# Edge-conditioned graph convolution layers with node feature normalisation

A Trainium2 kernel in raw Bass, and a series of changes to it. Each change is traced through the code, then its result is given.

The kernel runs several graph layers over edges held in groups of 25 tiles of 128 edges. For each group the tensor engine selects ten tiles of source rows by one-hot matmuls into the `p_sel` PSUM banks and the Pool queue gathers the other fifteen, while the vector engine multiplies the rows by edge features and builds the target one-hots. The tensor engine then sums blocks into `p_z`, the scalar engine copies each finished round into `z`, and `transpose_round`, `copy_transposed`, `messages_of` and `add_quad` carry it through `zT` and `p_agg` into `agg`. All engines are hand-ordered by counting semaphores, several of which start with a credit. The normalisation between layers rewrites the node table for the next pass.

## The inputs

The reference program's inputs, by name, type and shape:

~~~text
x: float32 [12500, 16]
src: int32 [400000]
dst: int32 [400000]
edge_attr_8: float32 [400000, 8]
L0_gnn_edge_w: float32 [3, 8, 256]
L0_gnn_edge_b: float32 [3, 256]
L0_gnn_root_w: float32 [3, 16, 16]
L0_gnn_root_b: float32 [3, 16]
L0_gnn_bn_gamma: float32 [2, 16]
L0_gnn_bn_beta: float32 [2, 16]
L0_gnn_pred_w: float32 [16, 16]
L0_gnn_pred_b: float32 [16]
~~~

## The kernel

This version passes the check below. Parts that the changes do not touch are left out, as marked.

~~~python
from contextlib import ExitStack
import concourse.bass as bass
from concourse import mybir
P = 128
ALU = mybir.AluOpType
ACT = mybir.ActivationFunctionType
AX_X = mybir.AxisListType.X
F32 = mybir.dt.float32
F32R = mybir.dt.float32r
I16 = mybir.dt.int16
I32 = mybir.dt.int32
U8 = mybir.dt.uint8
TILES = 25
RUN = 5
BLOCKS = TILES // RUN
PICKED = 10
FETCHED = TILES - PICKED
FOLD = 4
FOLD_BITS = 2
BANKS = 5
SLOTS = 5
PAIR = 2
GANG = 4
SPAN = 100
SHIFTS = 4
QUAD = 4
PARTS = (slice(0, 5), slice(5, 10))
HALF = 5
KEYS = 3
TURNS = 3
BREATH = 7
TRIPLE = 3
WIN = 32
FAR_WIN = 112
NODE_P = 125
ROOM = 4
SUB = 4
EPS = 1e-5
CREDIT = SLOTS
def gnn_kernel(nc, x, src, dst, edge_attr, edge_w, edge_b, root_w, root_b, gamma, beta, pred_w, pred_b, out):
    N, D = x.shape
    E, F = edge_attr.shape
    L = edge_w.shape[0]
    FD = F * D
    GE = P * TILES
    G = E // GE
    BODIES = G // SLOTS
    PER = N // NODE_P
    CHUNKS = PER // SUB
    CN = NODE_P * SUB
    NB = G * BLOCKS
    R = -(-NB // GANG)
    QROUNDS = QUAD * BLOCKS // GANG
    FAR = -(-N // FAR_WIN)
    assert E == G * GE and G == BODIES * SLOTS and FD == P and D * (F + 1) <= 512
    assert GANG * WIN == P and QROUNDS * SPAN <= 512 and FETCHED % RUN == PICKED % RUN == 0 and NB == BLOCKS * G
    assert N == NODE_P * PER and PER == CHUNKS * SUB and CHUNKS % SLOTS == 0 and CN <= 512
    FINE = -(-N // (P * FOLD))
    SELW = FINE * D
    assert SELW <= 512
    table = nc.dram_tensor("node_table", [N, D], F32, kind="Internal").ap()
    keys = nc.dram_tensor("edge_keys", [G * PICKED, P], I16, kind="Internal").ap()
    def blocks_of(a, tail=""):
        return a.rearrange(f"(n p j) {tail} -> n p j {tail}", p=P, j=RUN)
    src_b, dst_b, ea_b = blocks_of(src), blocks_of(dst), blocks_of(edge_attr, "f")
    with ExitStack() as ctx:
        def sb(name, shape, dt=F32):
            return ctx.enter_context(nc.sbuf_tensor(name, shape, dt))
        def ps(name, shape):
            return ctx.enter_context(nc.psum_tensor(name, shape, F32))
        def sem(name):
            return ctx.enter_context(nc.semaphore(name))
        idx = [sb(f"idx{u}", [P, FETCHED], I32) for u in range(SLOTS)]
        ea = [sb(f"ea{u}", [P, TILES, F]) for u in range(SLOTS)]
        WIDTH = D + FD
        TAKEN = slice(FETCHED, TILES)
# ... lines 77 to 81 left out
        x_far = xbig[:, 0:RUN * WIDTH].rearrange("p (a b) -> p a b", b=WIDTH)
        hot = [sb(f"hot{i}", [P, TILES, WIN]) for i in range(PAIR)]
        h_room = sb("h_room", [P, ROOM * SUB * NODE_P])
        xg = [sb(f"xg{u}", [P, TILES, D]) for u in range(SLOTS)]
# ... lines 86 to 95 left out
        NODES = FOLD * SELW
# ... lines 97 to 99 left out
        base_i = sb("base_i", [P, R], I32)
        base_f = sb("base_f", [P, R * GANG])
        slide = sb("slide", [P, R])
        merge = [sb(f"merge{i}", [P, SPAN]) for i in range(SHIFTS)]
        far_i = sb("far_i", [P, 1], I32)
        GP = G * PICKED
        USED = max(PER * D, NODES)
# ... lines 107 to 113 left out
        low_at = max(USED + NB * RUN, 2 * NODES)
        assert N + WIN < 1 << 15 and low_at + 3 * R * GANG <= TRIPLE * TILES * WIDTH
        dst_at = xbig[:, USED:USED + NB * RUN].rearrange("p (n j) -> p n j", j=RUN)
        low_p = xbig[:, low_at:low_at + NB]
        below_f = xbig[:, low_at:low_at + R * GANG]
        low_d = xbig[0:G, low_at + R * GANG:low_at + R * GANG + NB]
        apart_f = xbig[:, low_at + 2 * R * GANG:low_at + 3 * R * GANG]
        agg = sb("agg", [D, N + FAR_WIN])
        x_nm = xbig[0:NODE_P, 0:PER * D].rearrange("p (m d) -> p m d", d=D)
        stage = [h_room[0:NODE_P, u * SUB * D:(u + 1) * SUB * D].rearrange("p (a b) -> p a b", b=D)
# ... lines 124 to 144 left out
        z = [sb(f"z{i}", [P, D + FD]) for i in range(PAIR)]
        zT = sb("zT", [P, QROUNDS, SPAN])
        zxT = sb("zxT", [D, QROUNDS, SPAN])
        low_c = sb("low_c", [G, BLOCKS])
        ones = sb("ones", [P, P])
        far_p = sb("far_p", [P, 1])
        far_a = sb("far_a", [P, 1])
        ln_m = sb("ln_m", [NODE_P, PER])
        ln_v = sb("ln_v", [NODE_P, PER])
        ln_r = sb("ln_r", [NODE_P, PER])
        bn_s = sb("bn_s", [D, CHUNKS, 6])
        bn_m = sb("bn_m", [D, 2])
        bn_d = sb("bn_d", [D, 1])
        bn_r = sb("bn_r", [D, 1])
        bn_a = sb("bn_a", [D, 1])
        bn_t = sb("bn_t", [D, 1])
        bn_b = sb("bn_b", [D, 1])
        bn_diag = sb("bn_diag", [D, 2 * D])
        far_idx, far_ea, far_rel = (
            distance[i][:].rearrange("p a b -> p (a b)").bitcast(dt)[:, 0:n]
            for i, dt, n in ((0, I32, RUN), (1, F32, RUN * F), (2, F32, RUN)))
        far_ea = far_ea.rearrange("p (j f) -> p j f", f=F)
        far_hot = spread[:].rearrange("p a b c -> p (a b c)")[:, 0:RUN * FAR_WIN].rearrange("p (j w) -> p j w", w=FAR_WIN)
        far_z = z[0][0:FAR_WIN, :]
        far_zT = sb("far_zT", [P, FAR_WIN])
        far_zxT = sb("far_zxT", [D, FAR_WIN])
        far_col = sb("far_col", [P, 1])
        far_col_i = sb("far_col_i", [P, 1], I32)
        bank = [ps(f"bank{i}", [P, 512]) for i in range(8)]
        QUADS = -(-G // QUAD)
        p_z = [bank[i][:, 0:D + FD] for i in range(PAIR)]
        p_zT, p_zxT = bank[2][:, 0:SPAN], bank[2][0:D, SPAN:2 * SPAN]
        p_agg = [bank[2][q % GANG * WIN:q % GANG * WIN + D, q // GANG * SPAN:(q // GANG + 1) * SPAN]
                 for q in range(QROUNDS)]
        p_far, p_far_agg = bank[0][0:FAR_WIN, 0:D + FD], bank[1][0:D, 0:FAR_WIN]
        p_farT, p_farxT = bank[2][:, 0:FAR_WIN], bank[2][0:D, FAR_WIN:2 * FAR_WIN]
        p_sel = [bank[3 + i][:, 0:SELW] for i in range(BANKS)]
        p_t = [bank[i][0:NODE_P, 0:SUB * D].rearrange("p (m d) -> p m d", d=D) for i in range(TURNS)]
        WIDE = TILES * F
        p_norm = bank[6][0:NODE_P, 0:2 * D]
        p_r = [bank[i][0:D, 0:CN].rearrange("d (m p) -> d m p", m=SUB) for i in range(TURNS, 2 * TURNS)]
        p_root = [bank[TURNS + i // GANG][i % GANG * WIN:i % GANG * WIN + D, 0:CN].rearrange("d (m p) -> d m p", m=SUB)
                  for i in range(2 * GANG)]
        s_const = sem("const_loaded")
        s_dst = sem("dst_loaded")
        s_iota = sem("iota_done")
        s_v = sem("vector_step")
        s_base = sem("base_step")
        s_baseT = sem("base_step_of_tensor")
        s_flag = sem("flag_ready")
        s_ident = sem("ident_ready")
        s_var = sem("variance_ready")
        s_std = sem("std_ready")
        s_rows = sem("rows_ready")
        s_table = sem("table_written")
        s_w = sem("weights_set")
        s_stats = sem("chunk_stats")
        s_bn = sem("norm_ready")
        s_first = sem("chunk_in_agg")
        s_stage = sem("chunk_staged")
        s_chT = sem("chunk_transposed")
        s_hT = sem("chunk_normed")
        s_root = sem("chunk_products")
        s_sum = sem("layer_summed")
        s_diag = sem("norm_on_diagonals")
        s_norm = sem("norm_spread")
        s_node = sem("chunk_done")
        s_idx = [sem(f"edges_loaded{u}") for u in range(SLOTS)]
        s_gath = [sem(f"gathered{u}") for u in range(SLOTS)]
        s_src = sem("picked_sources_loaded")
        s_keyf = sem("keys_in_float")
        s_keyT = sem("keys_transposed")
        s_key16 = sem("keys_in_int16")
        s_keyd = sem("keys_written")
        s_key = [sem(f"keys_loaded{u}") for u in range(SLOTS)]
        s_nload = sem("nodes_loaded")
        s_tail = sem("tail_cleared")
        s_split = sem("upper_parts_ready")
        s_nodes = sem("nodes_split")
        s_dist = sem("distances_ready")
        s_low = sem("low_onehot_ready")
        s_pick = sem("tile_picked")
        s_taken = sem("pick_taken")
        s_mask = sem("masks_ready")
        s_xg = sem("picks_summed")
        s_xc = sem("rows_copied")
        s_hot = sem("onehot_ready")
        s_prod = sem("products_ready")
        s_seg = sem("segments_summed")
        s_merge = sem("merge_onehot_ready")
        s_z = sem("round_copied")
        s_T = sem("sums_transposed")
        s_zT = sem("transposed_copied")
        s_mm = sem("messages_ready")
        s_add = sem("messages_added")
        s_x = sem("x_loaded")
        s_out = sem("output_written")
        s_mark = sem("wait_passed")
        s_fgo = sem("far_group_begun")
        s_fload = sem("far_edges_loaded")
        s_fgath = sem("far_gathered")
        s_fprod = sem("far_products_ready")
        s_fv = sem("far_vector_step")
        s_fhot = sem("far_onehot_ready")
        s_fseg = sem("far_segments_summed")
        s_fz = sem("far_sums_copied")
        s_fT = sem("far_sums_transposed")
        s_fzT = sem("far_transposed_copied")
        s_fmm = sem("far_messages_ready")
        s_fadd = sem("far_messages_added")
        block = ctx.enter_context(nc.Block())
        def chunk_of(c):
            return agg[:, 0:N].rearrange("d (p m) -> d m p", m=PER)[:, bass.ds(c * SUB, SUB), :]
        def run_of(c):
            return agg[:, c * CN:(c + 1) * CN].rearrange("d (m p) -> d m p", m=SUB)
        def bodies(eng):
            for b in range(BODIES):
                yield b, b == 0, b == BODIES - 1
        def node_chunks(eng, n0):
            for c in range(CHUNKS):
                yield c, c % SLOTS, n0 + c
        def rounds_done(g):
            return R if g == G - 1 else BLOCKS * (g + 1) // GANG
        def rounds_of(g):
            return range(rounds_done(g - 1) if g else 0, rounds_done(g))
        def quad_rounds(q):
            return range(q * QROUNDS, min((q + 1) * QROUNDS, R))
        def landed(eng, layer, g):
            eng.wait_ge(s_gath[g % SLOTS], (layer * BODIES + g // SLOTS + 1) * 16 * FETCHED)
        def ends_quad(g):
            return g % QUAD == QUAD - 1 or g == G - 1
        def apart(eng):
            eng.sem_inc(s_mark, 1)
        def farthest(eng):
            eng.wait_ge(s_flag, 1)
            return eng.value_load(far_i[0:1, 0:1], min_val=0, max_val=N + WIN)
        @block.sync
        def _(sp):
# ... lines 283 to 289 left out
            sp.dma_start(pw[:], pred_w).then_inc(s_const, 16)
            sp.dma_start(pb[:], pred_b[None, :].to_broadcast([NODE_P, D])).then_inc(s_const, 16)
            def write_table(layer):
                sp.wait_ge(s_rows, layer + 1)
                sp.dma_start(table.rearrange("(p m) d -> p m d", m=PER), rows).then_inc(s_table, 16)
                sp.wait_ge(s_table, layer * 16 + 16)
                sp.wait_ge(s_tail, layer + 1)
                whole = N // P
                by_block = table[0:whole * P, :].rearrange("(m p) d -> p m d", p=P)
                for k in range(FOLD):
                    count = len(range(k, whole, FOLD))
                    sp.dma_start(nodes_raw[:, k, 0:count, :], by_block[:, k::FOLD, :]).then_inc(s_nload, 16)
                sp.dma_start(nodes_raw[0:N - whole * P, whole % FOLD, whole // FOLD, :],
                             table[whole * P:N, :]).then_inc(s_nload, 16)
            def load_far(layer):
                with sp.Fori(0, NB) as n:
                    sp.wait_ge(s_fgo, layer * NB + n + 1)
                    sp.dma_start(far_idx, src_b[bass.ds(n, 1), :, :].rearrange("n p j -> (n p) j")).then_inc(s_fload, 16)
                    sp.dma_start(far_ea, ea_b[bass.ds(n, 1), :, :, :].rearrange("n p j f -> (n p) j f")
                                 ).then_inc(s_fload, 16)
            def load_edges(layer, b, u):
                sp.wait_ge(s_prod, layer * G + b * SLOTS + (u + 1))
                n = (b * SLOTS + u) * BLOCKS
                sp.dma_start(idx[u][:].rearrange("p (a j) -> p a j", j=RUN),
                             src_b[n:n + FETCHED // RUN, :, :].rearrange("a p j -> p a j")).then_inc(s_idx[u], 16)
                sp.dma_start(ea[u][:].rearrange("p (a j) f -> p a (j f)", j=RUN),
                             ea_b[n:n + BLOCKS, :, :, :].rearrange("a p j f -> p a (j f)")).then_inc(s_idx[u], 16)
            def load_keys(layer, b, u):
                sp.wait_ge(s_keyd, 16)
                sp.wait_ge(s_low, (layer * G + b * SLOTS) * 2 + (2 * u + 2 * CREDIT - 2))
                sp.dma_start(
                    key[u % KEYS][:].rearrange("p t e -> p (t e)"),
                    keys[bass.ds((b * SLOTS + u) * PICKED, PICKED), :].rearrange("(a t) e -> a (t e)", a=1)
                    .to_broadcast([P, PICKED * P])).then_inc(s_key[u], 16)
            AHEAD = 2
            def load_others(layer):
                for u in range(AHEAD, SLOTS):
                    load_keys(layer, 0, u)
                for b in range(1, BODIES):
                    for u in range(SLOTS):
                        load_edges(layer, b, u)
                        load_keys(layer, b, u)
                far = farthest(sp)
                with sp.If(far > WIN - 1):
                    load_far(layer)
                sp.sem_inc(s_mark, 1)
# ... lines 336 to 361 left out
            def gather_far(layer):
                with pool.Fori(0, NB) as n:
                    pool.wait_ge(s_fload, (layer * NB + n) * 32 + 32)
                    apart(pool)
                    for j in range(RUN):
                        pool.indirect_dma_start(
                            out=x_far[:, j, 0:D], out_offset=None, in_=table[:, :],
                            in_offset=bass.IndirectOffsetOnAxis(ap=far_idx[:, j:j + 1], axis=0),
                        ).then_inc(s_fgath, 16)
# ... lines 371 to 392 left out
        def _(dve):
            steps = [0]
            def step(ins):
                steps[0] += 1
                ins.then_inc(s_v, 1)
                dve.wait_ge(s_v, steps[0])
# ... lines 399 to 403 left out
            def clear_tail():
                nc.vector.memset(nodes_raw[:, :, N // (P * FOLD):FINE, :], 0.0).then_inc(s_tail, 1)
# ... lines 406 to 416 left out
            step(nc.vector.tensor_copy(row[:], row_i[:]))
            nc.vector.tensor_scalar(ident[:], col[:], row[:, 0:1], None, ALU.is_equal).then_inc(s_ident, 1)
            dve.wait_ge(s_x, 16)
            step(nc.vector.tensor_reduce(ln_m[:], x_nm, AX_X, ALU.add))
# ... lines 421 to 431 left out
            clear_tail()
            nc.vector.tensor_scalar(rows, rows, 0.0, None, ALU.max).then_inc(s_rows, 1)
            dve.wait_ge(s_src, 32)
            step(nc.vector.tensor_scalar(src_int, src_pick, 7 + FOLD_BITS, None, ALU.logical_shift_right))
# ... lines 436 to 438 left out
            for c in range(PICKED):
                dve.wait_ge(s_keyT, c + 1)
                nc.vector.tensor_copy(key16[:, c, :], bank[c % 2][0:G, 0:P]).then_inc(s_key16, 1)
            dve.wait_ge(s_dst, 32)
            step(nc.vector.tensor_copy(dst_at, dst_at.bitcast(I32)))
# ... lines 444 to 476 left out
            def set_weights(layer):
                nc.vector.tensor_copy(w_now[:], w_all[:, bass.ds(layer, 1), :].rearrange("p l o -> p (l o)"))
                nc.vector.tensor_copy(eb_now[:], eb_all[:, bass.ds(layer, 1), :].rearrange("p l o -> p (l o)"))
                nc.vector.tensor_copy(rw_now[:], rw_all[:, bass.ds(layer, 1), :].rearrange("p l o -> p (l o)")
                                      ).then_inc(s_w, 1)
            def root_sums(layer):
                for c, u, n in node_chunks(dve, layer * 2 * CHUNKS):
                    dve.wait_ge(s_root, n + (1 + CREDIT))
                    nc.vector.tensor_scalar(run_of(c), p_root[c % len(p_root)], rb_all[:, bass.ds(layer, 1)], None,
                                            ALU.add).then_inc(s_node, 1)
                dve.wait_ge(s_node, (layer * 2 + 1) * CHUNKS + CREDIT)
                apart(dve)
            def segments_far(layer):
                with dve.Fori(0, NB) as n:
# ... lines 491 to 493 left out
                    nc.vector.tensor_scalar(far_rel, dst_rel[:, bass.ds(n, 1), :].rearrange("p n j -> p (n j)"),
                                            float(FAR_WIN - WIN), None, ALU.add).then_inc(s_fv, 1)
                    nc.vector.tensor_scalar(far_col[:], base_f[:, bass.ds(n, 1)], float(WIN - FAR_WIN), None,
                                            ALU.add).then_inc(s_fv, 1)
# ... lines 498 to 500 left out
                    with dve.Fori(0, FAR) as w:
                        m = m0 * FAR + w
                        dve.wait_ge(s_fv, done + w * 3 + 2)
                        nc.vector.tensor_scalar(far_rel, far_rel, -float(FAR_WIN), None, ALU.add).then_inc(s_fv, 1)
                        nc.vector.tensor_scalar(far_col[:], far_col[:], float(FAR_WIN), float(N), ALU.add,
                                                ALU.min).then_inc(s_fv, 1)
# ... lines 507 to 517 left out
            def onehots(buf, rel):
                _, tiles, wide = buf.shape
                return nc.vector.tensor_tensor(
                    buf, col[:, 0:wide].unsqueeze(1).to_broadcast([P, tiles, wide]),
                    rel.unsqueeze(2).to_broadcast([P, tiles, wide]), ALU.is_equal)
            def products(buf, rows_of, features):
                tiles = buf.shape[1]
                xj = rows_of.unsqueeze(2).to_broadcast([P, tiles, F, D])
                ef = features.unsqueeze(3).to_broadcast([P, tiles, F, D])
                return nc.vector.tensor_tensor(
                    buf[:, :, D:D + FD].rearrange("p j (f d) -> p j f d", d=D), xj, ef, ALU.mult)
            def split_nodes(layer):
                dve.wait_ge(s_keyd, 16)
                dve.wait_ge(s_nload, (layer + 1) * (16 * (FOLD + 1)))
                nc.vector.tensor_scalar(nodes_cut.bitcast(I32), nodes_raw.bitcast(I32), -(1 << 12), None,
                                        ALU.bitwise_and).then_inc(s_split, 1)
                dve.wait_ge(s_split, layer + 1)
                upper, lower = (nodes[i][:].rearrange("p k d f -> p k f d") for i in (1, 0))
                nc.vector.tensor_copy(upper, nodes_cut)
                nc.vector.tensor_tensor(lower, nodes_raw, nodes_cut, ALU.subtract).then_inc(s_nodes, 1)
                dve.wait_ge(s_nodes, layer + 1)
            def compare_targets(layer, b, u):
                k = layer * G + b * SLOTS + u
                dve.wait_ge(s_seg, k + CREDIT - 1)
                n = (b * SLOTS + u) * BLOCKS
                onehots(hot[k % PAIR][:], dst_rel[:, n:n + BLOCKS, :].rearrange("p n j -> p (n j)")).then_inc(s_hot, 1)
            def set_masks(layer, b, u):
                k = layer * G + b * SLOTS + u
                g = b * SLOTS + u
                dve.wait_ge(s_taken, k * PICKED)
                nc.vector.tensor_tensor(
                    mask[k % PAIR][:], col[:, 0:FINE].unsqueeze(1).to_broadcast([P, PICKED, FINE]),
                    fine[:, g * PICKED:(g + 1) * PICKED].unsqueeze(2).to_broadcast([P, PICKED, FINE]),
                    ALU.is_equal).then_inc(s_mask, 1)
            def take_picks(layer, b, u, half):
# ... lines 553 to 556 left out
                for t in range(t0, t1):
                    dve.wait_ge(s_pick, k * PICKED + t + (1 + PICKED))
                    nc.vector.tensor_tensor(
                        spread[:, t - t0, :, :],
                        mask[k % PAIR][:, t, :].unsqueeze(1).to_broadcast([P, D, FINE]),
                        p_sel[t % BANKS].rearrange("p (d f) -> p d f", d=D), ALU.mult).then_inc(s_taken, 1)
                dve.wait_ge(s_taken, k * PICKED + (t1 + PICKED))
                nc.vector.tensor_reduce(xg[u % SLOTS][:, FETCHED + t0:FETCHED + t1, :],
                                        spread[:, 0:t1 - t0, :, :], AX_X, ALU.add).then_inc(s_xg, 1)
            def multiply_picked(layer, b, u):
                k = layer * G + b * SLOTS + u
                dve.wait_ge(s_idx[u], (layer * BODIES + b) * 32 + 32)
                dve.wait_ge(s_xg, k * 2 + 2)
                dve.wait_ge(s_seg, k + CREDIT - 2)
                products(xw[k % TRIPLE][:, TAKEN, :], xg[u][:, TAKEN, :], ea[u][:, TAKEN, :])
            def multiply_fetched(layer, b, u):
                k = layer * G + b * SLOTS + u
                landed(dve, layer, b * SLOTS + u)
                here = slice(0, FETCHED)
                products(xw[k % TRIPLE][:, here, :], xg[u][:, here, :],
                         ea[u][:, here, :]).then_inc(s_prod, 1)
            def set_merges(layer, g):
                for r in rounds_of(g):
                    n = layer * R + r
                    if n >= SHIFTS:
                        dve.wait_ge(s_T, n - SHIFTS + 1)
                    nc.vector.tensor_scalar(merge[r % SHIFTS][:], col[:, 0:SPAN], slide[:, r:r + 1], None,
                                            ALU.is_equal).then_inc(s_merge, 1)
            def add_quad(layer, q):
                rounds = quad_rounds(q)
                bases = [dve.value_load(base_i[0:1, r:r + 1], min_val=0, max_val=N - 1) for r in rounds]
                dve.wait_ge(s_mm, layer * QUADS + q + 1)
                for r, base in zip(rounds, bases):
                    here = agg[:, bass.ds(base, SPAN)]
                    dve.wait_ge(s_add, layer * R + r + CREDIT)
                    nc.vector.tensor_tensor(here, here, p_agg[r % QROUNDS], ALU.add).then_inc(s_add, 1)
            def segments(layer):
                set_masks(layer, 0, 0)
# ... lines 595 to 612 left out
                add_quad(layer, QUADS - 1)
                dve.wait_ge(s_add, layer * R + (R + CREDIT))
                apart(dve)
                far = farthest(dve)
# ... lines 617 to 624 left out
            BN_STEPS = 6
            for layer in range(L - 1):
                segments(layer)
                taken = [0]
                def link(ins):
                    taken[0] += 1
                    ins.then_inc(s_v, 1)
                    dve.wait_ge(s_v, layer * BN_STEPS + (steps[0] + taken[0]))
# ... lines 633 to 646 left out
                nc.vector.tensor_scalar(bn_diag[:, 0:D], ident[0:D, 0:D], bn_a[:], None, ALU.mult)
                nc.vector.tensor_scalar(bn_diag[:, D:2 * D], ident[0:D, 0:D], bn_b[:], None,
                                        ALU.mult).then_inc(s_diag, 1)
                set_weights(layer + 1)
                dve.wait_ge(s_norm, layer + 1)
                dve.wait_ge(s_node, (layer * 2 + 2) * CHUNKS + CREDIT)
                apart(dve)
                scale, shift = (p_norm[:, i * D:(i + 1) * D].unsqueeze(1).to_broadcast([NODE_P, PER, D])
# ... lines 655 to 657 left out
                assert taken[0] == BN_STEPS
                nc.vector.tensor_scalar(rows, rows, 0.0, None, ALU.max).then_inc(s_rows, 1)
                compare_targets(layer + 1, 0, 0)
                root_sums(layer + 1)
# ... lines 662 to 665 left out
            for c, u, n in node_chunks(dve, (2 * L - 1) * CHUNKS):
                dve.wait_ge(s_root, n + (1 + CREDIT))
                nc.vector.tensor_tensor(rows[:, bass.ds(c * SUB, SUB), :], p_t[u % TURNS],
                                        x_nm[:, bass.ds(c * SUB, SUB), :], ALU.add).then_inc(s_node, 1)
            dve.wait_ge(s_node, 2 * L * CHUNKS + CREDIT)
            nc.vector.tensor_tensor(rows, rows, pb[:].unsqueeze(1).to_broadcast([NODE_P, PER, D]),
                                    ALU.add).then_inc(s_rows, 1)
        @block.scalar
        def _(act):
# ... lines 675 to 695 left out
            def normed(number, function=ACT.Relu, chunk=run_of, **norm):
                for c, u, n in node_chunks(act, number * CHUNKS):
                    act.wait_ge(s_root, n + 1)
                    nc.scalar.activation(hT[u][:], chunk(c), function, **norm).then_inc(s_hT, 1)
            normed(0)
            def copy_rounds(layer, g):
                for r in rounds_of(g):
                    n = layer * R + r
                    act.wait_ge(s_seg, layer * G + g + (1 + CREDIT))
                    if n >= PAIR:
                        act.wait_ge(s_T, n - PAIR + 1)
                    nc.scalar.activation(z[r % PAIR][:], p_z[r % PAIR], ACT.Copy).then_inc(s_z, 1)
            def copy_transposed(layer, g):
                for r in rounds_of(g):
                    if r % QROUNDS == 0 and layer + r:
                        act.wait_ge(s_mm, layer * QUADS + r // QROUNDS)
                    act.wait_ge(s_T, layer * R + r + 1)
                    nc.scalar.activation(zT[:, r % QROUNDS, :], p_zT, ACT.Copy)
                    nc.scalar.activation(zxT[:, r % QROUNDS, :], p_zxT, ACT.Copy).then_inc(s_zT, 1)
            def copy_segments_far(layer):
                with act.Fori(0, NB) as n:
                    with act.Fori(0, FAR) as w:
                        m = (layer * NB + n) * FAR + w
                        act.wait_ge(s_fseg, m + 1)
                        nc.scalar.activation(far_z, p_far, ACT.Copy).then_inc(s_fz, 1)
                        act.wait_ge(s_fT, m + 1)
                        nc.scalar.activation(far_zT[:], p_farT, ACT.Copy)
                        nc.scalar.activation(far_zxT[:], p_farxT, ACT.Copy).then_inc(s_fzT, 1)
            def compare_keys(layer, b, u, half, between=None):
                body = layer * BODIES + b + u // SLOTS
                k = layer * G + b * SLOTS + u
                u = u % SLOTS
                tiles = PARTS[half]
                act.wait_ge(s_key[u], body * 16 + 16)
                act.wait_ge(s_pick, k * PICKED + tiles.stop)
                before = k * (4 * FOLD) + half * 2 * FOLD
                act.wait_ge(s_dist, before + 1)
                for f in range(FOLD):
                    nc.scalar.activation(distance[f][:, 0:tiles.stop - tiles.start, :], key[u % KEYS][:, tiles, :], ACT.Abs,
                                         bias=low_id[:, f:f + 1]).then_inc(s_dist, 1)
                if between is not None:
                    copy_rounds(layer, between)
                for f in range(FOLD):
                    act.wait_ge(s_dist, before + f + 2)
                    nc.scalar.activation(low_hot[:, f, tiles, :], distance[f][:, 0:tiles.stop - tiles.start, :], ACT.Relu,
                                                bias=one[:], scale=-1.0).then_inc(s_dist, 1)
                act.wait_ge(s_dist, before + 2 * FOLD + 1)
                act.sem_inc(s_low, 1)
            def copy_picked_rows(layer, b, u):
                k = layer * G + b * SLOTS + u
                act.wait_ge(s_xg, k * 2 + 2)
                act.wait_ge(s_seg, k + CREDIT - 2)
                nc.scalar.activation(xw[k % TRIPLE][:, TAKEN, 0:D], xg[u][:, TAKEN, :], ACT.Copy).then_inc(s_xc, 1)
            def copy_fetched_rows(layer, b, u):
                k = layer * G + b * SLOTS + u
                landed(act, layer, b * SLOTS + u)
                nc.scalar.activation(xw[k % TRIPLE][:, 0:FETCHED, 0:D], xg[u][:, 0:FETCHED, :],
                                     ACT.Copy).then_inc(s_xc, 1)
            def copy_segments(layer):
                for u, half in ((0, 0), (0, 1), (1, 0), (1, 1)):
                    compare_keys(layer, 0, u, half)
                for b, first, last in bodies(act):
                    for u in range(SLOTS):
                        g = b * SLOTS + u
                        copy_picked_rows(layer, b, u)
                        copy_fetched_rows(layer, b, u)
                        if g:
                            copy_transposed(layer, g - 1)
                        if not (last and u >= SLOTS - 2):
                            compare_keys(layer, b, u + 2, 0)
                            compare_keys(layer, b, u + 2, 1, between=g)
                        else:
                            copy_rounds(layer, g)
                copy_transposed(layer, G - 1)
                far = farthest(act)
                with act.If(far > WIN - 1):
                    copy_segments_far(layer)
                act.sem_inc(s_mark, 1)
            for layer in range(L - 1):
                copy_segments(layer)
                for c, u, n in node_chunks(act, (layer * 2 + 1) * CHUNKS):
                    act.wait_ge(s_root, n + (1 + CREDIT))
                    nc.scalar.activation(rows[:, bass.ds(c * SUB, SUB), :], p_t[u % TURNS], ACT.Copy).then_inc(s_node, 1)
                act.wait_ge(s_var, layer + 2)
                nc.scalar.activation(bn_d[:], bn_m[:, 1:2], ACT.Sqrt, bias=eps[0:D, :]).then_inc(s_std, 1)
                act.wait_ge(s_bn, layer + 1)
                normed(layer * 2 + 2, bias=bn_b[:], scale=bn_a[:])
            copy_segments(L - 1)
            act.wait_ge(s_bn, L)
            normed(2 * L - 1, chunk=chunk_of)
        @block.tensor
        def _(pe):
            for _ in range(PICKED):
                pe.sem_inc(s_pick, 1)
            for _ in range(CREDIT):
                pe.sem_inc(s_root, 1)
                pe.sem_inc(s_seg, 1)
            pe.wait_ge(s_ident, 1)
            pe.wait_ge(s_keyf, 1)
            flat = key_f.rearrange("p g j -> p (g j)")
            for c in range(PICKED):
                if c >= 2:
                    pe.wait_ge(s_key16, c - 1)
                nc.tensor.transpose(bank[c % 2][0:G, 0:P], flat[:, c * G:(c + 1) * G], ident[:]).then_inc(s_keyT, 1)
            def find_bases():
                pe.wait_ge(s_key16, PICKED)
                pe.wait_ge(s_base, 1)
                for c in range(BLOCKS):
                    to = bank[0][0:G, c * P:(c + 1) * P] if c < GANG else bank[2][0:G, 0:P]
                    last = nc.tensor.transpose(to, low_p[:, c * G:(c + 1) * G], ident[:])
                last.then_inc(s_baseT, 1)
                pe.wait_ge(s_base, 2)
                nc.tensor.matmul(bank[1][:, 0:GANG * G], ones[0:G, :], low_d[:, 0:GANG * G], start=True, stop=True)
                nc.tensor.matmul(bank[2][:, P:P + G], ones[0:G, :], low_d[:, GANG * G:NB], start=True,
                                 stop=True).then_inc(s_baseT, 1)
                pe.wait_ge(s_base, 3)
                nc.tensor.transpose(bank[0][0:1, 0:P], far_p[:], ident[:]).then_inc(s_baseT, 1)
            for cb in range(CHUNKS // SLOTS):
                if cb == CHUNKS // SLOTS - 2:
# ... lines 815 to 824 left out
            def root_products(layer):
                pe.wait_ge(s_w, layer + 1)
                apart(pe)
                for c, u, n in node_chunks(pe, layer * 2 * CHUNKS):
                    pe.wait_ge(s_hT, layer * CHUNKS + c + 1)
                    pe.wait_ge(s_node, max(n - len(p_root) + 1, n - c) + CREDIT)
                    nc.tensor.matmul(p_root[c % len(p_root)], rw_now[:], hT[u][:], start=True, stop=True).then_inc(s_root, 1)
            root_products(0)
            def sum_tiles(g, buf, onehots):
                for j in range(RUN):
                    for a in range(BLOCKS):
                        n, t = g * BLOCKS + a, a * RUN + j
                        c = n % GANG
                        done = nc.tensor.matmul(p_z[n // GANG % PAIR][c * WIN:(c + 1) * WIN, :], onehots[:, t, :],
                                                buf[:, t, :], start=j == 0, stop=j == RUN - 1)
                return done
            def segment_sums_far(layer):
                with pe.Fori(0, NB) as n:
                    pe.wait_ge(s_fprod, layer * NB + n + 1)
                    apart(pe)
                    with pe.Fori(0, FAR) as w:
# ... lines 846 to 850 left out
                        last.then_inc(s_fseg, 1)
                        pe.wait_ge(s_fz, m + 1)
                        nc.tensor.transpose(p_farT, far_z[:, D:D + FD], ident[0:FAR_WIN, 0:FAR_WIN])
                        nc.tensor.transpose(p_farxT, far_z[:, 0:D], ident[0:FAR_WIN, 0:FAR_WIN]).then_inc(s_fT, 1)
                        pe.wait_ge(s_fzT, m + 1)
                        nc.tensor.matmul(p_far_agg, w_now[:], far_zT[:], start=True, stop=False)
                        nc.tensor.matmul(p_far_agg, eb_now[:], far_zxT[:], start=False, stop=True).then_inc(s_fmm, 1)
            def pick(layer, b, u, t):
                k = layer * G + b * SLOTS + u
                for half, tiles in enumerate(PARTS):
                    if t == tiles.start:
                        pe.wait_ge(s_low, k * 2 + (half + 1 + 2 * CREDIT))
                before = t - BANKS if t >= BANKS else max(range(t, PICKED, BANKS)) - PICKED
                pe.wait_ge(s_taken, k * PICKED + (before + 1 + PICKED))
                for f in range(FOLD):
                    for i in (1, 0):
                        last = nc.tensor.matmul(
                            p_sel[t % BANKS], low_hot[:, f, t, :],
                            nodes[i][:, f, :, :].rearrange("p d f -> p (d f)"),
                            start=(f, i) == (0, 1), stop=(f, i) == (FOLD - 1, 0))
                last.then_inc(s_pick, 1)
            def transpose_round(layer, r):
                n = layer * R + r
                pe.wait_ge(s_z, n + 1)
                pe.wait_ge(s_merge, n + 1)
                if n:
                    pe.wait_ge(s_zT, n)
                pe.wait_ge(s_add, layer * R + r - r % QROUNDS + CREDIT)
                nc.tensor.matmul(p_zT, z[r % PAIR][:, D:D + FD], merge[r % SHIFTS][:], start=True, stop=True)
                nc.tensor.matmul(p_zxT, z[r % PAIR][:, 0:D], merge[r % SHIFTS][:], start=True, stop=True).then_inc(s_T, 1)
            def messages_of(layer, q):
                rounds = quad_rounds(q)
                count = len(rounds)
                pe.wait_ge(s_zT, layer * R + rounds[-1] + 1)
                for first in range(0, count, GANG):
                    some = range(first, min(first + GANG, count))
                    for q in some:
                        nc.tensor.matmul(p_agg[q], w_now[:], zT[:, q, :], start=True, stop=False)
                    for q in some:
                        last = nc.tensor.matmul(p_agg[q], eb_now[:], zxT[:, q, :], start=False, stop=True)
                last.then_inc(s_mm, 1)
            def segment_sums(layer):
                pe.wait_ge(s_nodes, layer + 1)
                apart(pe)
                pe.wait_ge(s_node, (layer * 2 + 1) * CHUNKS + CREDIT)
                apart(pe)
                for t in range(PICKED):
                    pick(layer, 0, 0, t)
                for b, first, last in bodies(pe):
                    for u in range(SLOTS):
                        g = b * SLOTS + u
                        k = layer * G + g
                        ended = list(rounds_of(g - 1)) if g else []
                        for t in range(PICKED):
                            if not (last and u == SLOTS - 1):
                                pick(layer, b, u + 1, t)
                            if t in (1, 3) and t // 2 < len(ended):
                                transpose_round(layer, ended[t // 2])
                            if t == 7 and ended and ends_quad(g - 1):
                                messages_of(layer, (g - 1) // QUAD)
                        pe.wait_ge(s_hot, k + 1)
                        pe.wait_ge(s_xc, 2 * k + 2)
                        pe.wait_ge(s_prod, k + (1 + CREDIT))
                        behind = layer * R + ((g + 1) * BLOCKS - 1) // GANG - 1
                        if behind > 0:
                            pe.wait_ge(s_z, behind)
# ... lines 917 to 920 left out
                far = farthest(pe)
                with pe.If(far > WIN - 1):
                    segment_sums_far(layer)
                pe.sem_inc(s_mark, 1)
            for layer in range(L - 1):
                segment_sums(layer)
                pe.wait_ge(s_sum, layer + 1)
                for c, u, n in node_chunks(pe, (layer * 2 + 1) * CHUNKS):
                    pe.wait_ge(s_node, n + (CREDIT - 1))
                    apart(pe)
                    for m in range(SUB):
# ... lines 932 to 938 left out
            for c, u, n in node_chunks(pe, (2 * L - 1) * CHUNKS):
                pe.wait_ge(s_hT, L * CHUNKS + c + 1)
                pe.wait_ge(s_node, n + (CREDIT - 1))
                apart(pe)
                for m in range(SUB):
                    last = nc.tensor.matmul(p_t[u % TURNS][:, m, :], hT[u][:, m, :], pw[:], start=True, stop=True)
                last.then_inc(s_root, 1)
def kernel(**inputs):
# ... lines 947 to 959 left out
    for name, a in laid.items():
        a = _np.ascontiguousarray(a)
        arrays[f"in_{name}"] = a
        args.append(nc.dram_tensor(f"in_{name}", a.shape, _mybir.dt.from_np(a.dtype), kind="ExternalInput").ap())
    o = nc.dram_tensor("out_x", w["x"].shape, _mybir.dt.float32, kind="ExternalOutput").ap()
# ... lines 965 to 968 left out
~~~

## The check

Each version is built for the chip and then run in the instruction-level simulator with its race detector on. The run must end, and the outputs must be finite and agree with the reference within bounds. A version can fail by a data race (a PSUM bank conflict among them), a semaphore race, a deadlock, NaN or inf, wrong values, a read of memory that it has not written, or a refusal by the build. The simulator fills memory that was never written with NaN and refuses most reads of bytes that still belong to an earlier tile.

## Change 1, to the kernel above

~~~diff
--- before.py
+++ after.py
@@ -733,8 +733,6 @@
                 for f in range(FOLD):
                     nc.scalar.activation(distance[f][:, 0:tiles.stop - tiles.start, :], key[u % KEYS][:, tiles, :], ACT.Abs,
                                          bias=low_id[:, f:f + 1]).then_inc(s_dist, 1)
-                if between is not None:
-                    copy_rounds(layer, between)
                 for f in range(FOLD):
                     act.wait_ge(s_dist, before + f + 2)
                     nc.scalar.activation(low_hot[:, f, tiles, :], distance[f][:, 0:tiles.stop - tiles.start, :], ACT.Relu,
@@ -757,6 +755,8 @@
                 for b, first, last in bodies(act):
                     for u in range(SLOTS):
                         g = b * SLOTS + u
+                        if g:
+                            copy_rounds(layer, g - 1)
                         copy_picked_rows(layer, b, u)
                         copy_fetched_rows(layer, b, u)
                         if g:
~~~

The change takes `copy_rounds` out of `compare_keys` and calls `copy_rounds(layer, g - 1)` at the head of each later iteration in `copy_segments`, keeping the `else` branch. Two things are to be checked: whether the `s_seg` wait, now ahead of `copy_picked_rows`, can be met without a later scalar step, and whether each round is copied into `z` and counted in `s_z` exactly once per layer.

The head call `copy_rounds(layer, g - 1)` waits on `s_seg` for the sums of group `g - 1`. Before those sums the tensor engine waits on `s_xc` for that group's two row copies, which `copy_picked_rows` and `copy_fetched_rows` issue one iteration earlier. The wait needs no later scalar step.

In the last body at `u == SLOTS - 2`, the kept `else` runs `copy_rounds(layer, g)` with `g = G - 2`. The next scalar step is the head call of `g = G - 1`, which is `copy_rounds(layer, G - 2)` again. `rounds_of(G - 2)` is not empty, since each group adds five blocks and a round takes four.

The repeat writes the same `z[r % PAIR]` behind the same `s_seg` and `s_T` counts, already met. The first copy tells that it has landed through `s_z`, and `copy_rounds` never waits on it. So the two writes of one `z` buffer race. The extra `s_z` counts would also let `pe.wait_ge(s_z, n + 1)` pass early for later rounds, but the unordered rewrite comes first.

Verdict: it fails with a data race.

Result: the version failed with a data race.

~~~text
RaceCondition: Single-core race (core 0)
WRITE(z1) without proper synchronization with prior op WRITE(z1) which is Activation instruction #2788, but this WRITE is only synchronized with Activation instructions through #2785.
Prior Instruction I-50047 : ACT Activation wait:S[sums_transposed]>=152 out=[dt.float32@z1_set:[[144, 128], [1, 144]]] in=[dt.float32@bank1_set:[[512, 128], [1, 144]], 0, 1, 0] func=ActivationFunctionType.Copy  update:S[round_copied]++1
Current Instruction I-50053 : ACT Activation wait:S[sums_transposed]>=152 out=[dt.float32@z1_set:[[144, 128], [1, 144]]] in=[dt.float32@bank1_set:[[512, 128], [1, 144]], 0, 1, 0] func=ActivationFunctionType.Copy  update:S[round_copied]++1
~~~

## Change 2, to the kernel above

This one passes the check and is taken as given; later changes start from it.

~~~diff
--- before.py
+++ after.py
@@ -17,7 +17,7 @@
 FETCHED = TILES - PICKED
 FOLD = 4
 FOLD_BITS = 2
-BANKS = 5
+BANKS = 4
 SLOTS = 5
 PAIR = 2
 GANG = 4
@@ -174,7 +174,7 @@
         QUADS = -(-G // QUAD)
         p_z = [bank[i][:, 0:D + FD] for i in range(PAIR)]
         p_zT, p_zxT = bank[2][:, 0:SPAN], bank[2][0:D, SPAN:2 * SPAN]
-        p_agg = [bank[2][q % GANG * WIN:q % GANG * WIN + D, q // GANG * SPAN:(q // GANG + 1) * SPAN]
+        p_agg = [bank[7][q % GANG * WIN:q % GANG * WIN + D, q // GANG * SPAN:(q // GANG + 1) * SPAN]
                  for q in range(QROUNDS)]
         p_far, p_far_agg = bank[0][0:FAR_WIN, 0:D + FD], bank[1][0:D, 0:FAR_WIN]
         p_farT, p_farxT = bank[2][:, 0:FAR_WIN], bank[2][0:D, FAR_WIN:2 * FAR_WIN]
@@ -875,13 +875,13 @@
                 pe.wait_ge(s_merge, n + 1)
                 if n:
                     pe.wait_ge(s_zT, n)
-                pe.wait_ge(s_add, layer * R + r - r % QROUNDS + CREDIT)
                 nc.tensor.matmul(p_zT, z[r % PAIR][:, D:D + FD], merge[r % SHIFTS][:], start=True, stop=True)
                 nc.tensor.matmul(p_zxT, z[r % PAIR][:, 0:D], merge[r % SHIFTS][:], start=True, stop=True).then_inc(s_T, 1)
             def messages_of(layer, q):
                 rounds = quad_rounds(q)
                 count = len(rounds)
                 pe.wait_ge(s_zT, layer * R + rounds[-1] + 1)
+                pe.wait_ge(s_add, layer * R + rounds[0] + CREDIT)
                 for first in range(0, count, GANG):
                     some = range(first, min(first + GANG, count))
                     for q in some:
~~~

## Change 3, on top of change 2

~~~diff
--- before.py
+++ after.py
@@ -757,15 +757,16 @@
                 for b, first, last in bodies(act):
                     for u in range(SLOTS):
                         g = b * SLOTS + u
+                        if g:
+                            copy_rounds(layer, g - 1)
                         copy_picked_rows(layer, b, u)
                         copy_fetched_rows(layer, b, u)
                         if g:
                             copy_transposed(layer, g - 1)
                         if not (last and u >= SLOTS - 2):
                             compare_keys(layer, b, u + 2, 0)
-                            compare_keys(layer, b, u + 2, 1, between=g)
-                        else:
-                            copy_rounds(layer, g)
+                            compare_keys(layer, b, u + 2, 1)
+                copy_rounds(layer, G - 1)
                 copy_transposed(layer, G - 1)
                 far = farthest(act)
                 with act.If(far > WIN - 1):
~~~

The change calls `copy_rounds(layer, g - 1)` at the head of each later iteration in `copy_segments`, and `copy_rounds(layer, G - 1)` after the loop, replacing the earlier calls. Two things are to be checked: whether every round is copied into `z` and counted in `s_z` exactly once per layer, and whether the tensor engine's `s_z` waits and the scalar engine's `s_seg` and `s_T` waits form no cycle.

The head calls cover groups 0 to `G - 2`, and the call after the loop covers `G - 1`. `rounds_of(g)` starts where `rounds_of(g - 1)` stops, and `rounds_done(G - 1)` is `R`. `compare_keys` now always has `between=None` and copies nothing. Each round is copied once, and `s_z` rises by `R` per layer, as `n = layer * R + r` expects.

In the version it starts from, the copies of group `g - 1` stood between the `ACT.Abs` and `ACT.Relu` steps of iteration `g - 1`, or at its end. The move passes only four Relu steps and the `s_low` increment, which stand behind waits on `s_dist`, a count the scalar engine raises itself.

The tensor engine first needs these copies in iteration `g`: in `transpose_round`, and in `behind`, where ((g + 1) * 5 - 1) // 4 - 1 = 5g // 4 is `rounds_done(g - 1)`. The `s_seg` wait needs the sums of group `g - 1`, whose `s_xc` counts and `behind` rounds come from scalar iteration `g - 1`. A group ends at most two rounds, so the `s_T` wait names a round of group `g - 2` or older, transposed before those sums. Every wait points backward.

Verdict: it passes the check.

Result: the version passed the check.

## Change 4, on top of change 2

~~~diff
--- before.py
+++ after.py
@@ -17,7 +17,7 @@
 FETCHED = TILES - PICKED
 FOLD = 4
 FOLD_BITS = 2
-BANKS = 4
+BANKS = 5
 SLOTS = 5
 PAIR = 2
 GANG = 4
~~~

The change raises `BANKS` from four to five, so `p_sel` gains a fifth view, in `bank[7]`, while `p_agg` stays in that bank. Two things are to be checked: whether the `s_taken` waits in `pick` name the tile that last used each of the five banks, and whether accesses to `p_sel[4]` and `p_agg` are ordered wherever they share `bank[7]`.

With five banks, `pick` makes tile `t >= 5` wait for the take of tile `t - 5`, and tiles 0 to 4 wait for tiles 5 to 9 of the group before. Among the picks each bank is rewritten only after its last take. `p_sel[4]` is `bank[7]`, used by tiles 4 and 9 on all 128 partitions.

`p_agg` is in `bank[7]` too. `segment_sums` calls `messages_of` at `t == 7`, just after the pick of tile 7, whose wait proves only tiles 0, 1 and 2 of that group taken. Tile 4 already lies in `bank[7]`, and the vector read of it in `take_picks` may be pending. `messages_of` waits on `s_zT` and `s_add`; for the first quad of the first layer `rounds[0]` is 0, so that count needs no add at all. Neither names the take of tile 4.

The first matmul into `p_agg[0]` therefore writes quadrant 0 of `bank[7]` while the vector engine may still read it, a collision that the Trainium skill's PSUM page says the hardware does not arbitrate. Tile 9 would also overwrite `p_agg` with no wait for `add_quad`, but its pick is issued after `t == 7`.

Verdict: it fails with a data race.

Result: the version failed with a data race.

~~~text
PsumBankConflict: PSUM bank conflict (core 0): PE WRITE(bank7) and the earlier DVE READ(bank7) both use PSUM bank 7, partitions 0-31, and nothing orders them: the earlier instruction is DVE instruction #180 and engine PE is only synchronized with DVE instructions through #178. Two engines may not access one 2048-byte PSUM bank within the same 32-partition quadrant at the same time, reads included and whether or not their bytes overlap (here partitions 0-127 on DVE and 0-15 on PE): the bank is one single-ported RAM per partition and the hardware does not arbitrate. On trn2 the NEFF runs to completion and NRT reports TRAINIUM_NC_ERROR_TYPE_PSUM_COLLISION (NRT_EXEC_COMPLETED_WITH_ERR, code 1004), a colliding read can return corrupted data and a colliding Activation or DVE write is mostly dropped; measured for every pairing of a PE write, an Activation read or write and a DVE read or write in one block, clean across quadrants and across banks. Order the two with a semaphore wait, or put them on different banks. (neuron-cc's scheduler fences such pairs, in a pass concourse does not run; Tile serializes the accesses to each PSUM bank.)
[cut]
~~~
